# A change to a kernel

A Trainium2 kernel in Tile for eight cores. Each change is traced through the code before it is run; then its result is given, and at the end why.

## The inputs

From the reference program:

~~~python
kernel_name = 'mk_seq_postln_d1_jaxref_r8_41af75'
~~~

The reference program's inputs, by name, type and shape, before any split over the cores:

~~~text
L0_attn_hidden_states: bfloat16 [8, 512, 128]
L0_attn_W_in: bfloat16 [512, 128]
L0_attn_conv_w: bfloat16 [256, 4]
L0_attn_conv_b: bfloat16 [256]
L0_attn_log_dt: bfloat16 [256]
L0_attn_log_A_real: bfloat16 [256, 8]
L0_attn_A_imag: bfloat16 [256, 8]
L0_attn_C_re: bfloat16 [256, 8]
L0_attn_C_im: bfloat16 [256, 8]
L0_attn_D: bfloat16 [256]
L0_attn_W_out: bfloat16 [128, 256]
L0_ffn_gate_w: bfloat16 [8, 128]
L0_ffn_gate_b: bfloat16 [8]
L0_ffn_expert_bias: bfloat16 [8]
L0_ffn_w1: bfloat16 [8, 128, 512]
L0_ffn_b1: bfloat16 [8, 512]
L0_ffn_w2: bfloat16 [8, 512, 128]
L0_ffn_b2: bfloat16 [8, 128]
~~~

## The kernel

This version passes the check below.

~~~python
import ml_dtypes
import numpy as np
import concourse.bass as bass
import concourse.tile as tile
from concourse import mybir
from concourse.replica_groups import get_cc_xor_peer_info
BF = mybir.dt.bfloat16
F16 = mybir.dt.float16
F32 = mybir.dt.float32
AF = mybir.ActivationFunctionType
ALU = mybir.AluOpType
AX = mybir.AxisListType
ET = mybir.EngineType
GROUPS = [list(range(8))]
CORES = ("core_a", "core_b", "hbm")
MAGIC = 12582912.0
K_SCALE = 64.0
TWO_PI = 6.283185
ACT_EXPERTS = (0, 2)
BIAS_EXPERTS = (4, 6)
CAP = 128
DVE_EXPERTS = (1, 3, 5, 7)
def input_shard_spec():
    spec = {"L0_attn_hidden_states": (CORES, None, None)}
    for n in ("log_dt", "D"):
        spec["L0_attn_" + n] = (CORES,)
    for n in ("log_A_real", "A_imag", "C_re", "C_im"):
        spec["L0_attn_" + n] = (CORES, None)
    return spec
def _tables():
    t = np.arange(512)
    p = np.arange(128)
    f = np.concatenate([2 * t[:256], 511 - 2 * t[:256]])
    ph = 2 * np.pi * np.outer(t + 0.5, f + 0.5) / 1024
    fwd = np.stack([np.cos(ph) + np.sin(ph), np.cos(ph) - np.sin(ph)]).reshape(2, 4, 128, 512)
    fwd = fwd.transpose(2, 0, 1, 3).reshape(128, 8 * 512)
    ph = 2 * np.pi * np.outer(f + 0.5, t + 1.0) / 1024
    inv = np.stack([np.cos(ph), np.sin(ph)]).reshape(2, 4, 128, 512) * (K_SCALE / 1024)
    inv = inv.transpose(2, 0, 1, 3).reshape(128, 8 * 512)
    ident = np.eye(128)
    mask = (p[:, None] // 4 == np.arange(32)[None]) / K_SCALE
    upper = (p[:, None] < p[None]).astype(float)
    center = ident - 1.0 / 128
    e512 = np.tile(512.0 * np.arange(8) - 2048, (128, 4))
    small = np.concatenate([ident, mask, upper, center, e512, ident[::-1]], 1)
    tie = np.tile(-np.arange(8) * 2.0 ** -20, (128, 1))
    slot = 512.0 * np.arange(8)[None] - 2048 + p[:, None]
    first = np.tile(512.0 * np.arange(8) - 2048, (128, 1))
    f32c = np.concatenate([tie, slot, first], 1)
    bf = ml_dtypes.bfloat16
    return fwd.astype(np.float16), inv.astype(np.float16), small.astype(bf), f32c.astype(np.float32)
def kernel(tc, ins, outs):
    nc = tc.nc
    g = {k.split("_", 2)[2]: v for k, v in ins.items()}
    out = outs[0]
    fwd_np, inv_np, small_np, f32_np = _tables()
    fwd_d = nc.inline_tensor(fwd_np, name="dftmat")
    inv_d = nc.inline_tensor(inv_np, name="idftmat")
    small_d = nc.inline_tensor(small_np, name="smallc")
    f32_d = nc.inline_tensor(f32_np, name="f32c")
    mm = nc.tensor.matmul
    tr = nc.tensor.transpose
    act = nc.scalar.activation
    V, P = nc.vector, nc.gpsimd
    tt, ts, ptt, stt = V.tensor_tensor, V.tensor_scalar, P.tensor_tensor, V.scalar_tensor_tensor
    with (tc.sbuf_pool(name="cst", bufs=1) as cp, tc.sbuf_pool(name="wrk", bufs=2) as wp,
          tc.psum_pool(name="psa", bufs=5) as pa, tc.psum_pool(name="psb", bufs=3) as pb, tc.manual_schedule(engines={ET.PE, ET.DVE, ET.Activation, ET.SP, ET.Pool})):
        def sb(shape, dt, name):
            return cp.tile(shape, dt, name=name)
        def ps(name, dt=F32, pool=pa):
            return pool.tile([128, 512 if dt == F32 else 1024], dt, tag="a" if pool is pa else "b", name=name)
        small = sb([128, 576], BF, "small")
        ident, mask = small[:, 0:128], small[:, 128:160]
        upper, center, e512, flip = small[:, 160:288], small[:, 288:416], small[0:1, 416:448], small[:, 448:576]
        f32c = sb([128, 24], F32, "f32c")
        lp = sb([128, 3], BF, "lp")
        Ai = sb([128, 2], BF, "Ai")
        CC = sb([128, 2, 2], BF, "CC")
        drow = sb([1, 32], BF, "drow")
        x = sb([128, 4, 128], BF, "x")
        win = sb([128, 4, 128], BF, "win")
        cw = sb([128, 2, 4], BF, "cw")
        cb = sb([1, 256], BF, "cb")
        cs = sb([128, 8, 512], F16, "cs")
        ci = sb([128, 8, 512], F16, "ci")
        wout = sb([128, 256], BF, "wout")
        w1 = sb([128, 8, 512], BF, "w1")
        w2 = sb([128, 8, 4, 128], BF, "w2")
        b1 = sb([128, 8, 4], BF, "b1")
        b2r = sb([1, 1024], BF, "b2r")
        gw = sb([8, 128], BF, "gw")
        gbr = sb([128, 16], BF, "gbr")
        it = sb([128, 28], F32, "it")
        iu = sb([128, 132], F32, "iu")
        slots = sb([128, 8, 128], F16, "slots")
        sdma, adma, pdma = nc.sync.dma_start, nc.scalar.dma_start, nc.gpsimd.dma_start
        def par_in(n):
            return g[n][:, :].rearrange("h (a b) -> (h a) b", b=2)
        sdma(out=lp[:, 0:1], in_=bass.AP(g["log_dt"], 0, [[1, 32], [0, 4], [1, 1]]))
        sdma(out=lp[:, 1:3], in_=par_in("log_A_real"))
        pdma(out=CC[:, 0], in_=par_in("C_re"))
        P.iota(it[:, 0:16], pattern=[[-1, 16]], base=1, channel_multiplier=0, allow_small_or_imprecise_dtypes=True)
        P.iota(it[:, 16:24], pattern=[[-16, 8]], base=0, channel_multiplier=0, allow_small_or_imprecise_dtypes=True)
        P.iota(it[:, 24:28], pattern=[[-128, 4]], base=-1, channel_multiplier=0, allow_small_or_imprecise_dtypes=True)
        P.iota(iu[:, 0:128], pattern=[[1, 128]], base=-1, channel_multiplier=0, allow_small_or_imprecise_dtypes=True)
        P.iota(iu[:, 128:132], pattern=[[128, 4]], base=1, channel_multiplier=0, allow_small_or_imprecise_dtypes=True)
        pdma(out=CC[:, 1], in_=par_in("C_im"))
        pdma(out=drow[:], in_=g["D"][:].unsqueeze(0))
        sdma(out=Ai[:], in_=par_in("A_imag"))
        sdma(out=small[:], in_=small_d[:, :])
        sdma(out=cw[:], in_=g["conv_w"][:, :].rearrange("(c p) j -> p c j", p=128))
        sdma(out=x[:], in_=g["hidden_states"][:, :, :].rearrange("o (p i) d -> p (o i) d", i=4))
        sdma(out=cb[:], in_=g["conv_b"][:].unsqueeze(0))
        sdma(out=win[:], in_=g["W_in"][:, :].rearrange("(c p) d -> p c d", p=128))
        sdma(out=cs[:, 0:4], in_=fwd_d[:, 0:2048].rearrange("p (b f) -> p b f", b=4))
        sdma(out=cs[:, 4:8], in_=fwd_d[:, 2048:4096].rearrange("p (b f) -> p b f", b=4))
        sdma(out=wout[:], in_=g["W_out"][:, :])
        sdma(out=gw[:], in_=g["gate_w"][:, :])
        sdma(out=ci[:, 0:4], in_=inv_d[:, 0:2048].rearrange("p (b f) -> p b f", b=4))
        sdma(out=gbr[:, 0:8], in_=bass.AP(g["gate_b"], 0, [[0, 128], [1, 8]]))
        sdma(out=gbr[:, 8:16], in_=bass.AP(g["expert_bias"], 0, [[0, 128], [1, 8]]))
        sdma(out=f32c[:], in_=f32_d[:, :])
        sdma(out=b1[:], in_=g["b1"][:, :].rearrange("e (p c) -> p e c", c=4))
        sdma(out=b2r[:], in_=g["b2"][:, :].rearrange("e d -> (e d)").unsqueeze(0))
        dum = sb([128, 128], BF, "dum")
        V.memset(dum[:], 0.5)
        wrm = sb([128, 2], F32, "wrm")
        V.memset(wrm[:], 0.0)
        act(wrm[:, 0:1], wrm[:, 1:2], AF.Exp)
        wps = ps("wps")
        def warm(n, bank=wps):
            for _ in range(n):
                mm(bank[:], dum[:], dum[:].unsqueeze(1).to_broadcast([128, 4, 128]), start=True, stop=True)
        warm(9)
        ones = sb([1, 128], BF, "ones")
        V.memset(ones[:], 1.0)
        brow = sb([128, 1024], BF, "brow")
        V.memset(brow[:], 0.0)
        row0 = sb([128, 128], BF, "row0")
        V.memset(row0[:], 0.0)
        V.memset(row0[0:1], 1.0)
        onesq = sb([128, 128], BF, "onesq")
        V.memset(onesq[:], 1.0)
        e0 = sb([1, 128], BF, "e0")
        V.memset(e0[:], 0.0)
        V.memset(e0[:, 0:1], 1.0 / K_SCALE)
        epsc = sb([128, 1], F32, "epsc")
        V.memset(epsc[:], 1e-5)
        hpi = sb([128, 1], F32, "hpi")
        V.memset(hpi[:], float(np.pi / 2) - 1e-6)
        xT = sb([128, 515], BF, "xT")
        V.memset(xT[:, 0:3], 0.0)
        dA = sb([128, 3], F32, "dA")
        rr = sb([128, 2], F32, "rr")
        tht = sb([128, 2], F32, "tht")
        Ef = sb([128, 2, 28], F32, "Ef")
        E = sb([128, 2, 128], F32, "E")
        VV = sb([128, 2, 2, 128], F16, "VV")
        points = (slice(128, 132), slice(0, 128))
        sn, co, u, ra, fr, fa = ([sb([128, 2, n], F32, "%s%d" % (v, n)) for n in (4, 128)] for v in ("sn", "co", "u", "ra", "fr", "fa"))
        dt, Ae = dA[:, 0:1], dA[:, 1:3]
        gs = sb([128, 2, 2], F32, "gs")
        X1 = sb([128, 2, 2], F32, "X1")
        Y1 = sb([128, 2, 2], F32, "Y1")
        q = [sb([128, 2], F32, "q%d" % i) for i in range(5)]
        dg = sb([128, 2, 4, 128], BF, "dg")
        def diagonal(c, mul):
            mul(dg[:, c], ident.unsqueeze(1).to_broadcast([128, 4, 128]), cw[:, c].unsqueeze(2).to_broadcast([128, 4, 128]), ALU.mult)
        act(rr[:], lp[:, 1:3], AF.Exp, bias=lp[:, 0:1])
        act(dA[:], lp[:], AF.Exp)
        ts(tht[:], Ai[:], dt, float(1 / (2 * np.pi)), ALU.mult, ALU.mult)
        for j in range(2):
            act(Ef[:, j], it[:], AF.Exp, scale=rr[:, j:j + 1])
        act(wrm[:, 0:1], Ef[:, 1, 0:1], AF.Silu)
        ptt(q[0][:], Ae, Ae, ALU.mult)
        ptt(q[1][:], Ai[:], Ai[:], ALU.mult)
        ptt(q[2][:], q[0][:], q[1][:], ALU.add)
        ptt(X1[:], CC[:], Ae.unsqueeze(1).to_broadcast([128, 2, 2]), ALU.mult)
        ptt(Y1[:], CC[:], Ai[:].unsqueeze(1).to_broadcast([128, 2, 2]), ALU.mult)
        ptt(q[3][:], Y1[:, 1], X1[:, 0], ALU.subtract)
        ptt(q[4][:], X1[:, 1], Y1[:, 0], ALU.add)
        diagonal(0, ptt)
        diagonal(1, ptt)
        for k, n in enumerate((4, 128)):
            tt(u[k][:], iu[:, points[k]].unsqueeze(1).to_broadcast([128, 2, n]), tht[:].unsqueeze(2).to_broadcast([128, 2, n]), ALU.mult)
        for k in range(2):
            ts(ra[k][:], u[k][:], MAGIC, MAGIC, ALU.add, ALU.subtract)
        V.reciprocal(q[2][:], q[2][:])
        for k in range(2):
            tt(fr[k][:], u[k][:], ra[k][:], ALU.subtract)
        for k in range(2):
            stt(fa[k][:], fr[k][:], -1.0, fr[k][:], ALU.mult, ALU.min)
        stt(gs[:, 0], q[3][:], 2.0, q[2][:], ALU.mult, ALU.mult)
        stt(gs[:, 1], q[4][:], -2.0, q[2][:], ALU.mult, ALU.mult)
        for k in range(2):
            act(sn[k][:], fr[k][:], AF.Sin, scale=TWO_PI)
            act(co[k][:], fa[k][:], AF.Sin, scale=TWO_PI, bias=hpi[:])
        xtp = ps("xtp", BF)
        for i in range(4):
            tr(xtp[:, 128 * i:128 * i + 128], x[:, i], ident)
        act(xT[:, 3:515].rearrange("d (p i) -> d i p", i=4), xtp[:, 0:512].rearrange("d (i p) -> d i p", i=4), AF.Copy)
        xtr = ps("xtr")
        for i in range(4):
            mm(xtr[:, 65 * (3 - i):65 * (3 - i) + 65], x[:, i], flip[:, 0:65], start=True, stop=True)
        xTr = sb([128, 260], BF, "xTr")
        wx = [sb([128, 4, 128], F16, "wx%d" % c) for c in range(2)]
        wzp = ps("wzp", BF)
        for c in range(2):
            tr(wzp[:, 128 * c:128 * c + 128], win[:, 2 + c], ident)
        def fold_conv(c):
            wp_ = ps("wxp", pool=(pb, pa)[c])
            mm(wp_[:], win[:, c], dg[:, c], start=True, stop=True)
            act(wx[c][:], wp_[:].rearrange("p (j e) -> p j e", j=4), AF.Copy)
        fold_conv(0)
        warm(2)
        act(xTr[:].rearrange("d (n q) -> d q n", q=4), xtr[:, 0:260].rearrange("d (q n) -> d q n", q=4), AF.Copy)
        xp = [ps("xp0", pool=pb)]
        def conv_bias(c):
            mm(xp[c][:], ones[:], cb[:, 128 * c:128 * c + 128].unsqueeze(1).to_broadcast([1, 4, 128]), start=True, stop=False, skip_group_check=True)
        conv_bias(0)
        xp.append(ps("xp1", pool=pb))
        conv_bias(1)
        wz = sb([128, 256], BF, "wz")
        zs = sb([128, 2, 512], F16, "zs")
        Q = sb([128, 2, 2, 4], F32, "Q")
        p1 = sb([128, 2, 2], F32, "p1")
        p2 = sb([128, 2, 2], F32, "p2")
        F = sb([128, 2, 2], F32, "F")
        T1 = sb([128, 2, 2, 4], F32, "T1")
        T2 = sb([128, 2, 2, 4], F32, "T2")
        cf = sb([128, 2, 2, 4], F32, "cf")
        Bm = sb([128, 2, 2, 4, 32], F16, "Bm")
        tt(Q[:, 1], Ef[:, :, 24:28], sn[0][:], ALU.mult)
        tt(Q[:, 0], Ef[:, :, 24:28], co[0][:], ALU.mult)
        tt(E[:].rearrange("p j (a b) -> p j a b", b=16), Ef[:, :, 0:16].unsqueeze(2).to_broadcast([128, 2, 8, 16]),
           Ef[:, :, 16:24].unsqueeze(3).to_broadcast([128, 2, 8, 16]), ALU.mult)
        ptt(VV[:, 1], E[:], sn[1][:], ALU.mult)
        e1 = Q[:, :, :, 0]
        stt(p1[:], e1[:, 0:1].to_broadcast([128, 2, 2]), -1.0, gs[:], ALU.add, ALU.mult)
        tt(p2[:], gs[:], e1[:, 1:2].to_broadcast([128, 2, 2]), ALU.mult)
        tt(VV[:, 0], E[:], co[1][:], ALU.mult)
        tt(F[:, 0], p1[:, 0], p2[:, 1], ALU.subtract)
        tt(F[:, 1], p1[:, 1], p2[:, 0], ALU.add)
        Fb = [F[:, a].unsqueeze(1).unsqueeze(3).to_broadcast([128, 2, 2, 4]) for a in range(2)]
        tt(T1[:], Q[:], Fb[0], ALU.mult)
        tt(T2[:], Q[:], Fb[1], ALU.mult)
        stt(cf[:, 1], T1[:, 1], -1.0, T2[:, 0], ALU.mult, ALU.subtract)
        tt(cf[:, 0], T1[:, 0], T2[:, 1], ALU.subtract)
        for a in (1, 0):
            tt(Bm[:, a].rearrange("p j i h -> p (j i) h"), mask.unsqueeze(1).to_broadcast([128, 8, 32]),
               cf[:, a].rearrange("p j i -> p (j i)").unsqueeze(2).to_broadcast([128, 8, 32]), ALU.mult)
        xs = sb([128, 2, 4, 128], F16, "xs")
        xsd = sb([128, 2, 2, 2, 128], F16, "xsd")
        def fold(c):
            for n, op in enumerate((ALU.add, ALU.subtract)):
                tt(xsd[:, c, n], xs[:, c, 0:2], xs[:, c, 2:4], op)
        kt = sb([128, 128], F16, "kt")
        def in_proj(c, blocks):
            for i in blocks:
                o = xp[c][:, 128 * i:128 * i + 128]
                for j in range(4):
                    tok = xT[:, 128 * i + j:128 * i + j + 128] if i < 2 else xTr[:, 128 * i - 253 - j:128 * i - 125 - j]
                    mm(o, tok, wx[c][:, j], start=False, stop=j == 3, skip_group_check=True)
        kp = ps("kp")
        mm(kp[:, 0:32], e0[:], drow[:], start=True, stop=False, skip_group_check=True)
        fold_conv(1)
        in_proj(0, (0, 1))
        wop = ps("wop")
        for n, (a, j) in enumerate(((1, 0), (1, 1), (0, 0), (0, 1))):
            mm(kp[:, 0:128], VV[:, a, j], Bm[:, a, j].rearrange("p i h -> p (i h)"), start=False, stop=n == 3, skip_group_check=True)
        V.tensor_copy(kt[:], kp[:, 0:128])
        V.tensor_copy(wz[:], wzp[:, 0:256])
        idh = sb([128, 128], F16, "idh")
        V.tensor_copy(idh[:], ident)
        in_proj(0, (2, 3))
        act(xs[:, 0], xp[0][:].rearrange("p (i e) -> p i e", i=4), AF.Silu)
        kf = ps("kf")
        for b in range(8):
            fb = b % 4
            for i in range(4):
                mm(kf[:, 32 * b:32 * b + 32], cs[:, 4 * (b // 4) + i, 128 * fb:128 * fb + 128], kt[:, 32 * i:32 * i + 32],
                   start=i == 0, stop=i == 3)
        for c in range(2):
            mm(wop[:, 128 * c:128 * c + 128], wout[:, 128 * c:128 * c + 128], center, start=True, stop=True)
        mm(wop[:, 256:264], gw[:], ident[0:8, 0:8], start=True, stop=True)
        in_proj(1, range(4))
        act(xs[:, 1], xp[1][:].rearrange("p (i e) -> p i e", i=4), AF.Silu)
        km = sb([128, 2, 4, 32], F16, "km")
        V.tensor_copy(km[:], kf[:, 0:256].rearrange("p (a b h) -> p a b h", a=2, b=4))
        kall = sb([128, 8, 256], F16, "kall")
        with tc.collective(replica_groups=GROUPS, shared_outs=[kall[:]], sems=1) as cc:
            (recv,) = cc.sems
            inc = cc.remote_dma_broadcast_einops(kall[:], km[:].rearrange("p a b h -> p (a b h)"), remote_sem=recv, repeat="R p f -> S p R f")
            cc.wait_inc(recv, inc, acquire=[kall[:]])
        fold(0)
        for t in (ci[:, 4, 0:1], w1[:, 0, 0:1], w2[:, 0, 0, 0:1], slots[:, 0, 0:1]):
            V.tensor_copy(t, km[:, 0, 0, 0:1])
        sdma(out=ci[:, 4:8], in_=inv_d[:, 2048:4096].rearrange("p (b f) -> p b f", b=4))
        for k in (1, 0):
            sdma(out=w2[:, k:8:2], in_=g["w2"][k:8:2].rearrange("e (p c) d -> p e c d", c=4))
        sdma(out=w1[:], in_=g["w1"][:, :, :].rearrange("e d f -> d e f"))
        P.iota(slots[:], pattern=[[512, 8], [1, 128]], base=-2048, channel_multiplier=0, allow_small_or_imprecise_dtypes=True)
        wog = sb([128, 2, 144], F16, "wog")
        idg = sb([128, 144], BF, "idg")
        gwT = sb([128, 8], BF, "gwT")
        V.tensor_copy(gwT[:], wop[:, 256:264])
        V.tensor_copy(idg[:, 0:128], center)
        Xf = sb([128, 8, 2, 4, 32], F16, "Xf")
        def spectrum(c, a):
            xf = ps("xf", pool=pb)
            for fb in range(4):
                for i in range(2):
                    mm(xf[:, 128 * fb:128 * fb + 128], cs[:, 4 * a + i, 128 * fb:128 * fb + 128], xsd[:, c, a ^ (fb // 2), i], start=i == 0, stop=i == 1)
            o, v = Xf[:, 4 * c:4 * c + 4, a].rearrange("p r b h -> p b r h"), xf[:].rearrange("p (b r h) -> p b r h", b=4, r=4)
            act(o, v, AF.Copy)
        g2 = ps("g2")
        mm(g2[:, 0:8], center, gwT[:], start=True, stop=True)
        V.tensor_copy(idg[:, 128:136], g2[:, 0:8])
        tt(idg[:, 136:144], g2[:, 0:8], idg[:, 128:136], ALU.subtract)
        V.tensor_copy(wog[:, :, 0:128], wop[:, 0:256].rearrange("p (c d) -> p c d", c=2))
        spectrum(0, 0)
        spectrum(0, 1)
        fold(1)
        wg = ps("wg")
        for c in range(2):
            for h in range(2):
                mm(wg[:, 8 * c:8 * c + 8], wout[:, 128 * c:128 * c + 128], idg[:, 128 + 8 * h:136 + 8 * h], start=h == 0, stop=h == 1)
        wgv = wg[:, 0:16].rearrange("p (c e) -> p c e", c=2)
        spectrum(1, 0)
        spectrum(1, 1)
        rp = [ps("rp%d" % h) for h in range(3)]
        for c in range(2):
            zp = ps("zp")
            mm(zp[:], wz[:, 128 * c:128 * c + 128], xT[:, 3:515], start=True, stop=True)
            act(zs[:, c], zp[:], AF.Silu)
        act(wrm[:, 0:1], Xf[:, 7, 1, 0, 0:1], AF.Sqrt, scale=0.0)
        def rblk(i, cols=slice(0, 144)):
            o = 144 if i == 2 else 0
            return rp[(0, 1, 0, 2)[i]][:, o + cols.start:o + cols.stop]
        Pf = sb([128, 2, 4, 8, 32], F16, "Pf")
        gt = sb([128, 2, 512], F16, "gt")
        kv = kall[:].rearrange("p r (a f) -> p r a f", a=2)
        xv = Xf[:].rearrange("p r a b h -> p r a (b h)")
        pv = Pf[:].rearrange("p a b r h -> p a r b h")
        ms = [sb([128, 4, 4, 128], F16, "m%d" % c) for c in range(2)]
        Cf = sb([128, 2, 2, 2, 4, 32], F16, "Cf")
        yps = [ps("yp", pool=pb) for _ in range(3)]
        def product(c, k, mul):
            R = slice(4 * c, 4 * c + 4)
            mul(ms[c][:, k], xv[:, R, 1 if k in (1, 3) else 0], kv[:, R, 1 if k in (0, 3) else 0], ALU.mult)
        def combine(c, a):
            R = slice(4 * c, 4 * c + 4)
            m = ms[c][:].rearrange("p k r (b h) -> p k r b h", b=4)
            tt(pv[:, a, R], m[:, 2 * a], m[:, 2 * a + 1], (ALU.add, ALU.subtract)[a])
        def inverse(a):
            R = slice(4, 8)
            for b in range(4):
                mm(yps[0][:], Pf[:, a, b, 0:4].rearrange("p r h -> p (r h)"), ci[:, 4 * a + b], start=a + b == 0, stop=a + b == 4)
        def fold_inverse(a):
            for n, op in enumerate((ALU.add, ALU.subtract)):
                tt(Cf[:, a, n], Pf[:, a, 0:2, 4:8], Pf[:, a, 2:4, 4:8], op)
            for n in range(2):
                odd = 1 - (a ^ n)
                for b in range(2):
                    mm(yps[1 + odd][:, 0:256], Cf[:, a, n, b].rearrange("p r h -> p (r h)"), ci[:, 4 * a + b, odd:512:2],
                       start=a + b == 0, stop=a + b == 2)
        yc = sb([128, 512], F16, "yc")
        product(0, 2, ptt)
        product(1, 2, ptt)
        product(1, 3, ptt)
        gbs = sb([128, 8], F32, "gbs")
        ptt(gbs[:], gbr[:, 0:8], gbr[:, 8:16], ALU.add)
        ptt(gbs[:], gbs[:], f32c[:, 0:8], ALU.add)
        b1f = sb([128, 8, 4], F32, "b1f")
        P.tensor_copy(b1f[:], b1[:])
        nb1 = sb([128, 8, 4], BF, "nb1")
        P.tensor_scalar(nb1[:], b1[:], -1.0, None, ALU.mult)
        P.tensor_copy(brow[0:1], b2r[:])
        V.tensor_copy(wog[:, :, 128:136], wgv)
        product(0, 0, tt)
        product(0, 1, tt)
        tt(wog[:, :, 136:144], wgv, wog[:, :, 128:136], ALU.subtract)
        combine(0, 0)
        def input_rows(i):
            mm(rblk(i), xT[:, 3 + i:515:4], idg[:], start=i != 2, stop=False, skip_group_check=True)
        for i in range(3):
            input_rows(i)
        inverse(0)
        input_rows(3)
        product(0, 3, tt)
        product(1, 0, tt)
        product(1, 1, tt)
        combine(0, 1)
        inverse(1)
        combine(1, 0)
        fold_inverse(0)
        combine(1, 1)
        fold_inverse(1)
        act(yc[:], yps[0][:], AF.Copy)
        bb = ps("bb")
        def relu_shift(n):
            e = DVE_EXPERTS[n]
            for c in range(4):
                mm(bb[0:1, 128 * n:128 * n + 128], b1[:, e, c:c + 1], w2[:, e, c], start=c == 0, stop=c == 3, skip_group_check=True)
        relu_shift(0)
        tt(gt[:, 0], yc[:], zs[:, 0], ALU.mult)
        for i in range(4):
            mm(rblk(i), gt[:, 0, i:512:4], wog[:, 0], start=False, stop=False, skip_group_check=True)
        for h in range(2):
            tt(gt[:, 1, h:512:2], yps[1 + h][:, 0:256], zs[:, 1, h:512:2], ALU.mult)
            for i in (h, h + 2):
                mm(rblk(i), gt[:, 1, i:512:4], wog[:, 1], start=False, stop=True, skip_group_check=True)
        ssq = sb([128, 7], F32, "ssq")
        st1 = sb([128, 6], F32, "st1")
        junk = [sb([128, 128], F32, "junk%d" % i) for i in range(3)]
        sd = sb([128, 4], F32, "sd")
        rs = sb([128, 4], F32, "rs")
        for i in (0, 2, 1):
            act(junk[i][:], rblk(i, slice(0, 128)), AF.Square, scale=128.0 ** -0.5, accum_out=ssq[:, 2 * i:2 * i + 1])
        V.bn_stats(st1[:], rblk(3, slice(0, 128)))
        V.bn_aggr(ssq[:, 5:7], st1[:])
        act(sd[:], ssq[:, 0:7:2], AF.Sqrt, bias=epsc[:])
        la = sb([128, 4, 8], F32, "la")
        lb = sb([128, 4, 8], F32, "lb")
        mx = sb([128, 4], F32, "mx")
        oh = sb([128, 4, 8], BF, "oh")
        lg = [(slice(0, 4, 2), rp[0][:, 0:288].rearrange("p (i e) -> p i e", i=2)),
              (slice(3, 4), rp[2][:, 0:144].unsqueeze(1)), (slice(1, 2), rp[1][:, 0:144].unsqueeze(1))]
        for k, v in lg:
            V.tensor_copy(lb[:, k], v[:, :, 128:136])
        for k, v in lg:
            tt(lb[:, k], lb[:, k], v[:, :, 136:144], ALU.add)
        tt(la[:], sd[:].unsqueeze(2).to_broadcast([128, 4, 8]), gbs[:].unsqueeze(1).to_broadcast([128, 4, 8]), ALU.mult)
        V.reciprocal(rs[:], sd[:])
        tt(la[:], la[:], lb[:], ALU.add)
        V.tensor_reduce(mx[:], la[:], AX.X, ALU.max)
        tt(oh[:], la[:], mx[:].unsqueeze(2).to_broadcast([128, 4, 8]), ALU.is_equal)
        x1b = sb([128, 4, 128], BF, "x1b")
        cum = ps("cum")
        mm(cum[:, 0:32], ones[:], e512, start=True, stop=False, skip_group_check=True)
        hps = {}
        def prefill(e):
            hps[e] = ps("hp", pool=pb)
            if e in ACT_EXPERTS:
                mm(hps[e][:], ident, b1[:, e].unsqueeze(2).to_broadcast([128, 4, 128]), start=True, stop=False, skip_group_check=True)
        db = ps("db")
        bbs = sb([1, 512], BF, "bbs")
        hps[1] = ps("hp", pool=pb)
        for n in range(1, 4):
            relu_shift(n)
        prefill(0)
        prefill(2)
        act(bbs[:], bb[0:1], AF.Copy)
        for i in range(4):
            act(x1b[:, i], rblk(i, slice(0, 128)), AF.Copy, scale=rs[:, i:i + 1])
        x1r = sb([128, 4, 128], BF, "x1r")
        P.tensor_copy(x1r[:], x1b[:])
        b8, r8 = (t[0:1].rearrange("o (e d) -> o e d", d=128) for t in (b2r, brow))
        s8 = bbs[:].rearrange("o (e d) -> o e d", d=128)
        tt(r8[:, 1:8:2], s8, b8[:, 1:8:2], ALU.add)
        for k in range(4):
            mm(hps[1][0:1, 0:8], onesq[:, 0:1], oh[:, k], start=k == 0, stop=k == 3)
        mm(cum[:, 0:32], upper, oh[:].rearrange("p i e -> p (i e)"), start=False, stop=False, skip_group_check=True)
        for k in range(3):
            mm(cum[:, 8 * k + 8:32], onesq[:], oh[:, k:k + 1].to_broadcast([128, 3 - k, 8]), start=False, stop=k == 2, skip_group_check=True)
        ds_ = sb([128, 4, 8], F32, "ds")
        dst = sb([128, 4], F32, "dst")
        dsh = sb([128, 4], F16, "dsh")
        load = sb([1, 1], mybir.dt.int32, "load")
        Pm = sb([128, 4, 8, 128], BF, "Pm")
        dB = sb([128, 512], F16, "dB")
        PT = sb([128, 8, 512], BF, "PT")
        xsT = sb([128, 8, 128], BF, "xsT")
        xg = [ps("xg%d" % h) for h in range(2)]
        y2s = [ps("y2") for _ in range(2)]
        V.tensor_reduce(load[:], hps[1][0:1, 0:8], AX.X, ALU.max)
        tt(ds_[:], cum[:, 0:32].rearrange("p (i e) -> p i e", i=4), oh[:], ALU.mult)
        V.tensor_reduce(dst[:], ds_[:], AX.X, ALU.add)
        for h in range(2):
            for i in range(4):
                ts(Pm[:, i, 4 * h:4 * h + 4], slots[:, 4 * h:4 * h + 4], dst[:, i:i + 1], None, ALU.is_equal)
            if h == 0:
                V.tensor_copy(dsh[:], dst[:])
        for h in (1, 0):
            mm(y2s[h][:], row0[:], brow[:].rearrange("o (a b f) -> o a b f", a=2, b=2)[:, :, h], start=True, stop=False, skip_group_check=True)
        def read(t):
            return nc.values_load(t, engines=[ET.PE, ET.DVE, ET.Activation], min_val=0, max_val=512,
                                  skip_runtime_bounds_check_because="it only picks a branch, and a count of 512 tokens is at most 512")
        busiest = read(load[0:1, 0:1])
        with tc.If(busiest > CAP):
            dB2 = sb([128, 512], F16, "dB2")
            Pq = sb([128, 4, 128], BF, "Pq")
            xq = sb([128, 128], BF, "xq")
            hq = sb([128, 4, 128], BF, "hq")
            yq = sb([128, 128], BF, "yq")
            PTq = sb([128, 512], BF, "PTq")
            late = sb([128, 512], BF, "late")
            left = sb([128, 8], F32, "left")
            base = sb([128, 8], F32, "base")
            one = sb([128, 8], F32, "one")
            t8 = sb([128, 8], F32, "t8")
            b1s = sb([128, 4, 8], F32, "b1s")
            top, shift, back, which = (sb([128, 1], F32, v) for v in ("top", "shift", "back", "which"))
            bq = sb([128, 4], F32, "bq")
            pick = sb([1, 2], mybir.dt.int32, "pick")
            for k in range(4):
                mm(db[:, 128 * k:128 * k + 128], dsh[:, k:k + 1].to_broadcast([128, 128]), idh[:], start=True, stop=True)
            for k in range(4):
                mm(xg[1][:, 0:8], onesq[:], oh[:, k], start=k == 0, stop=k == 3)
            act(dB2[:], db[:], AF.Copy)
            act(left[:], xg[1][:, 0:8], AF.Copy, scale=1.0 / 1024)
            V.tensor_copy(base[:], f32c[:, 16:24])
            ts(base[:], base[:], float(CAP), None, ALU.add)
            tt(left[:], left[:], f32c[:, 0:8], ALU.add)
            def busiest_left():
                V.tensor_reduce(top[:], left[:], AX.X, ALU.max)
                ts(pick[:, 0:1], top[0:1], 1024.0, 0.25, ALU.mult, ALU.add)
            def further(last):
                ts(one[:], left[:], top[:], None, ALU.is_equal)
                tt(t8[:], one[:], base[:], ALU.mult)
                V.tensor_reduce(shift[:], t8[:], AX.X, ALU.add)
                ts(back[:], shift[:], -1.0, None, ALU.mult)
                tt(t8[:], one[:], f32c[:, 0:8], ALU.mult)
                V.tensor_reduce(which[:], t8[:], AX.X, ALU.add)
                ts(pick[:, 1:2], which[0:1], -2.0 ** 20, None, ALU.mult)
                tt(b1s[:], b1f[:].rearrange("p e c -> p c e"), one[:].unsqueeze(1).to_broadcast([128, 4, 8]), ALU.mult)
                V.tensor_reduce(bq[:], b1s[:], AX.X, ALU.add)
                for i in range(4):
                    ts(Pq[:, i], slots[:, 4], shift[:], dst[:, i:i + 1], ALU.add, ALU.is_equal)
                ts(PTq[:], dB2[:], back[:], f32c[:, 12:13], ALU.add, ALU.is_equal)
                if not last:
                    stt(left[:], one[:], -CAP / 1024.0, left[:], ALU.mult, ALU.add)
                    stt(base[:], one[:], float(CAP), base[:], ALU.mult, ALU.add)
                    busiest_left()
                e = nc.values_load(pick[0:1, 1:2], engines=[ET.PE], min_val=0, max_val=7,
                                   skip_runtime_bounds_check_because="it is the index of an expert")
                for i in range(4):
                    mm(xg[1][:, 0:128], x1b[:, i], Pq[:, i], start=i == 0, stop=i == 3)
                act(xq[:], xg[1][:, 0:128], AF.Copy)
                for c in range(4):
                    mm(db[:, 128 * c:128 * c + 128], w1[:, bass.ds(e, 1), c:512:4].rearrange("p o f -> p (o f)"), xq[:], start=True, stop=True)
                for c in range(4):
                    act(hq[:, c], db[:, 128 * c:128 * c + 128], AF.Relu, bias=bq[:, c:c + 1])
                mm(xg[1][:, 0:128], ones[:], b2r[:, bass.ds(e * 128, 128)], start=True, stop=False)
                for c in range(4):
                    mm(xg[1][:, 0:128], hq[:, c], w2[:, bass.ds(e, 1), c].rearrange("p o d -> p (o d)"), start=False, stop=c == 3)
                act(yq[:], xg[1][:, 0:128], AF.Copy)
                for i in range(4):
                    mm(xg[0][:, 128 * i:128 * i + 128], PTq[:, 128 * i:128 * i + 128], yq[:], start=True, stop=True)
                act(late[:], xg[0][:], AF.Copy)
                tt(x1r[:], x1r[:], late[:].rearrange("p (i d) -> p i d", i=4), ALU.add)
            def rest(n):
                further(n == 1)
                if n > 1:
                    with tc.If(read(pick[0:1, 0:1]) > CAP):
                        rest(n - 1)
            busiest_left()
            rest(512 // CAP - 1)
        def gather(i, h):
            mm(xg[h][:], x1b[:, i], Pm[:, i, 4 * h:4 * h + 4].rearrange("p e s -> p (e s)"), start=i == 0, stop=i == 3)
        def unperm(e):
            (P if e > 4 else V).tensor_scalar(PT[:, e], dB[:], f32c[:, 8 + e:9 + e], None, ALU.is_equal)
        y = sb([128, 8, 128], BF, "y")
        hTs = {}
        def up(e):
            hp = hps[e]
            pre = e in ACT_EXPERTS
            for c in range(4):
                mm(hp[:, 128 * c:128 * c + 128], w1[:, e, c:512:4], xsT[:, e], start=not pre, stop=True, skip_group_check=True)
            hT = hTs[e] = wp.tile([128, 4, 128], BF, name="hT", bufs=4)
            hv = hp[:].rearrange("p (c s) -> p c s", c=4)
            if pre:
                act(hT[:], hv, AF.Relu)
            elif e in BIAS_EXPERTS:
                for c in range(4):
                    act(hT[:, c], hv[:, c], AF.Relu, bias=b1f[:, e, c:c + 1])
            else:
                tt(hT[:], hv, nb1[:, e].unsqueeze(2).to_broadcast([128, 4, 128]), ALU.max)
        def down(e):
            y2 = y2s[e // 2 % 2][:, 256 * (e // 4):256 * (e // 4) + 256]
            o = 128 * (e % 2)
            for c in range(4):
                mm(y2[:, o:o + 128], hTs[e][:, c], w2[:, e, c], start=False, stop=c == 3, skip_group_check=True)
            if e % 2:
                act(y[:, e - 1:e + 1], y2.rearrange("p (e d) -> p e d", e=2), AF.Copy)
        r2s = []
        def r2b(i):
            return r2s[i][:, 0:128]
        def unsort(i, es, last=False):
            for e in es:
                mm(r2b(i), PT[:, e, 128 * i:128 * i + 128], y[:, e], start=False, stop=last and e == es[-1], skip_group_check=True)
        def residual(i):
            r2s.append(ps("r2", pool=pb if i == 3 else pa))
            mm(r2b(i), ident, x1r[:, i], start=True, stop=False, skip_group_check=True)
        for i in range(4):
            gather(i, 0)
        for k in range(4):
            mm(db[:, 128 * k:128 * k + 128], dsh[:, k:k + 1].to_broadcast([128, 128]), idh[:], start=True, stop=True)
        for e in range(0, 4, 2):
            act(xsT[:, e:e + 2], xg[0][:, 128 * e:128 * e + 256].rearrange("p (e s) -> p e s", e=2), AF.Copy)
        act(dB[:], db[:], AF.Copy)
        gather(0, 1)
        gather(1, 1)
        for e in (5, 6, 7):
            unperm(e)
        up(0)
        up(1)
        gather(2, 1)
        gather(3, 1)
        for e in range(4, 8, 2):
            act(xsT[:, e:e + 2], xg[1][:, 128 * e - 512:128 * e - 256].rearrange("p (e s) -> p e s", e=2), AF.Copy)
        up(2)
        for e in range(2):
            unperm(e)
        down(0)
        prefill(3)
        up(3)
        down(1)
        prefill(4)
        up(4)
        unperm(2)
        down(2)
        prefill(5)
        up(5)
        unperm(3)
        down(3)
        prefill(6)
        up(6)
        for i in range(3):
            residual(i)
        down(4)
        prefill(7)
        up(7)
        unperm(4)
        down(5)
        residual(3)
        for i in range(2):
            unsort(i, (0, 1, 2, 3))
        down(6)
        down(7)
        for i in range(2):
            unsort(i, (4, 5))
        unsort(2, (0, 1, 2, 3))
        unsort(3, (0,))
        for i in range(2):
            unsort(i, (6, 7), last=True)
        unsort(2, (4, 5, 6, 7), last=True)
        unsort(3, (1, 2, 3, 4, 5, 6, 7), last=True)
        fin = [sb([128, 2, 128], BF, "fin%d" % h) for h in range(2)]
        every = [sb([128, 7, 256], BF, "every%d" % h) for h in range(2)]
        nm2 = sb([128, 2], F32, "nm2")
        ov = out[:, :, :].rearrange("r (p i) d -> p r i d", i=4)
        st2 = sb([128, 4, 6], F32, "st2")
        mv2 = sb([128, 4, 2], F32, "mv2")
        sd2 = sb([128, 4], F32, "sd2")
        rs2 = sb([128, 4], F32, "rs2")
        for i in range(2):
            V.bn_stats(st2[:, i], r2b(i))
        for i in range(2):
            V.bn_aggr(mv2[:, i], st2[:, i])
        xc = sb([128, 2, 128], F32, "xc")
        V.bn_stats(st2[:, 2], r2b(2))
        for h in range(2):
            i = 2 * h + 1
            k = slice(2 * h, 2 * h + 2)
            act(sd2[:, k], mv2[:, k, 1], AF.Sqrt, bias=epsc[:])
            ts(nm2[:, h:h + 1], mv2[:, i, 0:1], -1.0, None, ALU.mult)
            act(xc[:, h], r2b(i), AF.Identity, bias=nm2[:, h:h + 1])
            if h == 0:
                V.bn_stats(st2[:, 3], r2b(3))
            V.reciprocal(rs2[:, k], sd2[:, k])
            if h == 0:
                for n in (2, 3):
                    V.bn_aggr(mv2[:, n], st2[:, n])
            ts(fin[h][:, 0], r2b(2 * h), mv2[:, 2 * h, 0:1], rs2[:, 2 * h:2 * h + 1], ALU.subtract, ALU.mult)
            act(fin[h][:, 1], xc[:, h], AF.Copy, scale=rs2[:, i:i + 1])
        with tc.collective(replica_groups=GROUPS, shared_outs=[t[:] for t in every], sems=2, stream="out") as cc:
            for arm in tc.SwitchCoreId([ET.Pool, ET.SP]):
                r = arm.logical % 8
                peers = [get_cc_xor_peer_info(arm.logical - r + k, k, node_id_4=arm.node_id_4) for k in range(1, 8)]
                if r:
                    to = peers[r - 1]
                    for h in range(2):
                        cc.remote_dma(every[h][:, r - 1], fin[h][:].rearrange("p i d -> p (i d)"), remote_sem=cc.sems[h],
                                      pid=to.peer_pid, routing_id=to.peer_routing_id, dma_engine_mask=to.peer_dma_mask)
                else:
                    cc.wait_entry_barrier(synchronizes=[t[:] for t in every])
                    for h in range(2):
                        sdma(out=ov[:, 0, 2 * h:2 * h + 2], in_=fin[h][:])
                    for h in range(2):
                        cc.wait_inc(cc.sems[h], sum(p.peer_dma_mask.bit_count() for p in peers), acquire=[every[h][:]])
                        sdma(out=ov[:, 1:8, 2 * h:2 * h + 2], in_=every[h][:].rearrange("p r (i d) -> p r i d", i=2))
~~~

## The check

Each version is built for the chip and then run in the instruction-level simulator with its race detector on. The run must end, and the outputs must be finite and agree with the reference within bounds. A version can fail by a data race, a semaphore race, a deadlock, NaN or inf, wrong values, a read of memory that it has not written, or a refusal by the build. The simulator fills memory that was never written with NaN and refuses most reads of bytes that still belong to an earlier tile. Tile gives a tile its slot at its first write; tiles of one tag take their slots in the order in which the code first writes them, while other ready work may be reordered; a deadlock over slots is found when the kernel is built. The race detector takes semaphore waits and drains, with what follows from them, as order. Queue order serves between TensorE's matmuls and transposes, except in the row-tile case below; on another engine it does not order a compute instruction's write after an earlier compute instruction's read, whatever the distance. It also counts as data races, when nothing orders them, two engines on one PSUM bank and 32-partition quadrant, reads included; two matmuls from different row tiles of one tiling mode into one bank and quadrant; and two Pool instructions in which different Q7 cores both read or both write the same 16 partitions, the cores being counted from each operand's start partition. A wait on an engine's compute instruction covers its earlier compute instructions. Most reads of SBUF or PSUM bytes last written under another tensor's name are refused, padding included.

## Change 1, to the kernel above

~~~diff
--- before.py
+++ after.py
@@ -652,7 +652,6 @@
         ov = out[:, :, :].rearrange("r (p i) d -> p r i d", i=4)
         st2 = sb([128, 4, 6], F32, "st2")
         mv2 = sb([128, 4, 2], F32, "mv2")
-        sd2 = sb([128, 4], F32, "sd2")
         rs2 = sb([128, 4], F32, "rs2")
         for i in range(2):
             V.bn_stats(st2[:, i], r2b(i))
@@ -663,12 +662,11 @@
         for h in range(2):
             i = 2 * h + 1
             k = slice(2 * h, 2 * h + 2)
-            act(sd2[:, k], mv2[:, k, 1], AF.Sqrt, bias=epsc[:])
+            P.tensor_scalar(rs2[:, k], mv2[:, k, 1], 1e-5, -0.5, ALU.add, ALU.pow)
             ts(nm2[:, h:h + 1], mv2[:, i, 0:1], -1.0, None, ALU.mult)
             act(xc[:, h], r2b(i), AF.Identity, bias=nm2[:, h:h + 1])
             if h == 0:
                 V.bn_stats(st2[:, 3], r2b(3))
-            V.reciprocal(rs2[:, k], sd2[:, k])
             if h == 0:
                 for n in (2, 3):
                     V.bn_aggr(mv2[:, n], st2[:, n])
~~~

### Trace

1. Diff hunks, in order.
- Hunk 1 drops the SBUF tile `sd2` ([128, 4] F32, pool `cst`).
- Hunk 2a drops `act(sd2[:, k], mv2[:, k, 1], AF.Sqrt, bias=epsc[:])` and adds `P.tensor_scalar(rs2[:, k], mv2[:, k, 1], 1e-5, -0.5, ALU.add, ALU.pow)`.
- Hunk 2b drops `V.reciprocal(rs2[:, k], sd2[:, k])`. No other pool tag, PSUM bank or explicit semaphore changes.

2. Leftover uses of `sd2`. Its only accesses were the two dropped lines. The earlier statistics use `sd` and `rs`, which are separate names. `epsc` is still read by `act(sd[:], ssq[:, 0:7:2], AF.Sqrt, bias=epsc[:])`. No undefined name remains, and SBUF use falls.

3. Arithmetic. Before: rs2 = 1/sqrt(var + 1e-5). Now: op0 adds 1e-5 to the variance and op1 raises the sum to -0.5, which is the same function. The argument order (output, input, scalar 1, scalar 2, op0, op1) matches `ts(ra[k][:], u[k][:], MAGIC, MAGIC, ALU.add, ALU.subtract)`. A variance from `bn_aggr` is non-negative up to rounding, and the rows carry normalised data plus expert output, so the base is well above zero. No NaN arises, and the result goes to fp32 before the bf16 `fin`.

4. Is column 1 of `mv2` the variance? The old Sqrt read the same `mv2[:, k, 1]`, while `mv2[:, i, 0:1]` is negated as the mean. The pair is consistent.

5. Trip h = 0: k = 0:2, i = 1. `mv2[:, 0]` and `mv2[:, 1]` are written by the two `V.bn_aggr(mv2[:, i], st2[:, i])` calls before the loop. The Pool read of [128, 2] at a step of two elements follows them in trace order, so Tile derives a VectorE-to-Pool wait. `rs2[:, 0:2]` is then written. Its readers are the VectorE `ts(fin[0][:, 0], ...)` with `rs2[:, 0:1]` and the ScalarE copy with `rs2[:, 1:2]`. Both come later in the text, so both get a wait on Pool.

6. Trip h = 1: k = 2:4, i = 3. Columns 2 and 3 of `mv2` come from `for n in (2, 3): V.bn_aggr(mv2[:, n], st2[:, n])`, executed in trip 0 under `if h == 0`. `st2[:, 2]` is written before the loop and `st2[:, 3]` in trip 0. So the read in trip 1 finds written data. `rs2[:, 2:4]` is disjoint from the columns read in trip 0, so the second write overwrites nothing still needed.

7. Could trip 0's Pool read of `mv2[:, 0:2, 1]` race with `bn_aggr` writing `mv2[:, 2]` and `mv2[:, 3]`? The bytes differ: partition-row elements 1 and 3 against 4 to 7. Even if tracking is coarser, it only adds a wait from VectorE to an earlier Pool instruction, which itself needs only earlier VectorE work. No cycle forms.

8. Pool legality. The Trainium skill says GpSimd cannot touch PSUM; both `mv2` and `rs2` come from `sb`, hence SBUF. The operands are fp32 with both scalars immediate. `P.tensor_scalar` is already used for `nb1` and for `unperm(5)` to `unperm(7)`. Whether Pool's `tensor_scalar` takes `ALU.pow` is the one open question: the skill does not say, and no printed line uses `pow`. It stays a residual risk of refusal.

9. Pool neighbours. Earlier comes `unperm(7)`, writing `PT[:, 7]`; later comes the `SwitchCoreId` arm. The two new instructions start at partition 0 in input and output, so core k keeps partitions 16k to 16k+15 in both. No two different cores touch one 16-partition group. Pool order is fixed by `manual_schedule`, and its earlier work does not depend on `rs2`.

10. Removed waits. The dropped Sqrt waited on `bn_aggr`, and the dropped reciprocal on Sqrt. Does ScalarE still wait for what it reads? `act(xc[:, h], ...)` reads `nm2` from VectorE and PSUM from TensorE, with its own dependencies; the final copy reads `rs2` under a new Pool dependency. In PSUM, `r2b(1)` is read by `bn_stats` on VectorE and then by ScalarE; the intervening `nm2` value comes after that `bn_stats` on VectorE, so its wait covers it. For h = 1, `nm2` likewise follows `bn_stats(st2[:, 3], r2b(3))`. The bank stays ordered.

11. `ts(fin[h][:, 0], r2b(2 * h), ...)` takes one PSUM tensor plus two pointer scalars, both fp32 and so of the same dtype, as the dtype rule requires. Activation tables: dropping the late Sqrt leaves Identity and Copy, and load placement belongs to the compiler.

12. Weighing. The riskiest new access is Pool's read of `mv2[:, 2:4, 1]`, closed by the `bn_aggr` calls under `if h == 0`. Values, ordering and space close. Only the acceptance of `pow` on Pool is unproven, which would be a build refusal. The forecast is a pass.

Verdict before the run: it passes the check (chance of passing: 83 in 100).

### Result

The version was refused by the build.

~~~text
AssertionError: tensor_scalar on nc.gpsimd: op0=add and op1=pow must each be one of bypass, add, subtract, mult, max, min, is_equal, is_gt, is_ge, is_le, is_lt, the Pool engine's TENSOR_SCALAR op set (neuron-cc: NCC_IXCG966 "Instruction engine check failed (Pool)"; a bit-vector op pair is a Vector-engine-only form there, NCC_IBIR766). not_equal and the bit-vector ops run on nc.vector.tensor_scalar; divide, pow, mod and abs_max on neither engine's tensor_scalar
~~~

## Trying a fix

Step 8 left open whether Pool's `tensor_scalar` takes `ALU.pow`; the message refuses `op1=pow` on both engines, while `op0=add` is allowed. The `rs2` line is the only use. A repair must form the inverse root from permitted operations, still without the late Sqrt.

~~~diff
--- before.py
+++ after.py
@@ -654,4 +654,5 @@
         mv2 = sb([128, 4, 2], F32, "mv2")
         rs2 = sb([128, 4], F32, "rs2")
+        rn = sb([128, 2, 4], F32, "rn")
         for i in range(2):
             V.bn_stats(st2[:, i], r2b(i))
@@ -663,5 +664,12 @@
             i = 2 * h + 1
             k = slice(2 * h, 2 * h + 2)
-            P.tensor_scalar(rs2[:, k], mv2[:, k, 1], 1e-5, -0.5, ALU.add, ALU.pow)
+            P.tensor_scalar(rn[:, 0, k], mv2[:, k, 1], 1e-5, -0.5, ALU.add, ALU.mult)
+            P.tensor_scalar(rs2[:, k], rn[:, 0, k], -1.0, 0.5, ALU.mult, ALU.add)
+            V.reciprocal(rs2[:, k], rs2[:, k])
+            for _ in range(8):
+                ptt(rn[:, 1, k], rs2[:, k], rs2[:, k], ALU.mult)
+                ptt(rn[:, 1, k], rn[:, 1, k], rn[:, 0, k], ALU.mult)
+                P.tensor_scalar(rn[:, 1, k], rn[:, 1, k], 1.5, None, ALU.add)
+                ptt(rs2[:, k], rs2[:, k], rn[:, 1, k], ALU.mult)
             ts(nm2[:, h:h + 1], mv2[:, i, 0:1], -1.0, None, ALU.mult)
             act(xc[:, h], r2b(i), AF.Identity, bias=nm2[:, h:h + 1])
~~~

Only add and mult remain on Pool. With a = var + 1e-5, the seed 2 / (1 + a) never exceeds 1 / sqrt(a), so the Newton steps rise towards the root without overshoot; eight suffice for a from about 1/400 to 400. `rn` takes 32 bytes per partition. Every operand starts at partition 0, and the Pool-VectorE-Pool chain waits on no later VectorE work. A variance far outside that range is the remaining risk, and a small one. Chance of passing: 90 in 100.

The patched version passed the check.

The run confirms that the patched version, not run on a chip, builds and passes. It cures the fault, keeping `sd2` and the late Sqrt out. It gives up part of the change: `V.reciprocal` returns, and Pool runs 34 instructions per trip instead of one. "Only add and mult remain on Pool" holds for the patched lines; `unperm` uses `is_equal` there. At the range's ends, eight steps stop about 0.2% short.

## Why change 1 failed

The deciding rule comes from the message: Pool's `tensor_scalar` has a closed op set, checked for each of its two ops when the instruction is built, and one op outside the set refuses the whole version. Values, waits and order play no part. Before the change nothing on Pool needed a power: the late inverse root went through a ScalarE Sqrt and `V.reciprocal`.

On a chip. The build refuses this version, so no program exists and nothing reaches a chip.

The trace in hindsight. Step 8 went wrong in its weighing. It put the right question, "Whether Pool's `tensor_scalar` takes `ALU.pow` is the one open question", and left it as a residual risk; step 12 forecast a pass on top of it. The precedents in step 8, `nb1` and `unperm`, use only `mult` and `is_equal`, so they support the instruction on Pool but not this op. The kernel before the change has no `ALU.pow` at all, which showed that the op was untested and deserved much more weight than the forecast gave it.

The steps on the arithmetic and on the `mv2` columns, 3, 5 and 6, hold.

To carry over. When a change moves arithmetic onto Pool's `tensor_scalar`, check each ALU op against that engine's op set for that instruction; an existing call with other ops proves nothing for `pow`.
